# Ring matmuls of four middle images moved to split float32r operands, with the high and low halves made on ScalarE and GpSimd

A Trainium2 kernel in raw Bass, reviewed for correctness before it was run.

## The reference

~~~python
import numpy as np
import jax
import jax.numpy as jnp
def _softmax(x, axis=-1):
    return jax.nn.softmax(x, axis=axis)
def _gelu(x):
    return jax.nn.gelu(x, approximate=True)
def _silu(x):
    return jax.nn.silu(x)
def _sigmoid(x):
    return jax.nn.sigmoid(x)
def _layernorm(x, axis=-1, eps=1e-05):
    m = jnp.mean(x, axis=axis, keepdims=True)
    v = jnp.var(x, axis=axis, keepdims=True)
    return (x - m) / jnp.sqrt(v + eps)
def _scatter_add(tgt, idx, src, axis=0):
    return tgt.at[idx].add(src)
def _segment_sum(src, seg, n):
    return jax.ops.segment_sum(src, seg, n)
kernel_name = 'mk_conv_preact_d1_conv_nchw128_r4_928f8c'
def setup_inputs(seed: int=0):
    np.random.seed(seed)
    _w = jnp.asarray
    def _rec_inputs():
        import jax
        import jax.numpy as jnp
        _gk = jax.random.key(seed)
        x = -7.109e-05 + 0.9999 * jax.random.normal(jax.random.fold_in(_gk, 1), (8, 32, 64, 64), jnp.float32)
        return x
    x = _rec_inputs()
    def _L0_conv_setup():
        import jax, jax.numpy as jnp
        import numpy as np
        B, C, H, W = (8, 32, 64, 64)
        KERNELS = [1, 3, 5]
        def _dwconv(x, w, k):
            return jax.lax.conv_general_dilated(x, w, window_strides=(1, 1), padding=[(k // 2, k // 2), (k // 2, k // 2)], dimension_numbers=('NCHW', 'OIHW', 'NCHW'), feature_group_count=x.shape[1])
        key = jax.random.key(seed)
        ks = jax.random.split(key, 5)
        x = jax.random.normal(ks[0], (B, C, H, W), jnp.float32)
        w1 = jax.random.normal(ks[1], (4 * C, 1, 1, 1), jnp.float32) * 0.2
        w3 = jax.random.normal(ks[2], (4 * C, 1, 3, 3), jnp.float32) * 0.1
        w5 = jax.random.normal(ks[3], (4 * C, 1, 5, 5), jnp.float32) * 0.05
        w_proj = jax.random.normal(ks[4], (4 * C, 12 * C, 1, 1), jnp.float32) * 0.02
        return {'x': x, 'w1': w1, 'w3': w3, 'w5': w5, 'w_proj': w_proj}
    _L0_conv_all = _L0_conv_setup()
    _L0_conv_in = {k: v for k, v in _L0_conv_all.items() if k in ('w1', 'w3', 'w5', 'w_proj')}
    del _L0_conv_all
    return {'x': x, 'L0_conv_w1': _L0_conv_in['w1'], 'L0_conv_w3': _L0_conv_in['w3'], 'L0_conv_w5': _L0_conv_in['w5'], 'L0_conv_w_proj': _L0_conv_in['w_proj']}
def reference(x, L0_conv_w1, L0_conv_w3, L0_conv_w5, L0_conv_w_proj):
    import jax
    import jax.numpy as jnp
    def _L0_conv_ref(x, w1, w3, w5, w_proj):
        import jax, jax.numpy as jnp
        import numpy as np
        B, C, H, W = (8, 32, 64, 64)
        KERNELS = [1, 3, 5]
        def _dwconv(x, w, k):
            return jax.lax.conv_general_dilated(x, w, window_strides=(1, 1), padding=[(k // 2, k // 2), (k // 2, k // 2)], dimension_numbers=('NCHW', 'OIHW', 'NCHW'), feature_group_count=x.shape[1])
        xd = jnp.concatenate([x[:, :, 0::2, 0::2], x[:, :, 0::2, 1::2], x[:, :, 1::2, 0::2], x[:, :, 1::2, 1::2]], axis=1)
        feats = jnp.concatenate([_dwconv(xd, w1, 1), _dwconv(xd, w3, 3), _dwconv(xd, w5, 5)], axis=1)
        y = jnp.einsum('bchw,oc->bohw', feats, w_proj[:, :, 0, 0])
        c = y.shape[1] // 4
        ll, lh, hl, hh = jnp.split(y, 4, axis=1)
        out = jnp.zeros((y.shape[0], c, y.shape[2] * 2, y.shape[3] * 2), y.dtype)
        out = out.at[:, :, 0::2, 0::2].set(ll).at[:, :, 0::2, 1::2].set(lh).at[:, :, 1::2, 0::2].set(hl).at[:, :, 1::2, 1::2].set(hh)
        return out
    def _gn(v, G=32, eps=1e-05):
        B_, C_, H_, W_ = v.shape
        g = v.reshape(B_, G, C_ // G, H_, W_)
        m = jnp.mean(g, axis=(2, 3, 4), keepdims=True)
        s = jnp.var(g, axis=(2, 3, 4), keepdims=True)
        return ((g - m) / jnp.sqrt(s + eps)).reshape(v.shape)
    def _ln_c(v, eps=1e-06):
        m = jnp.mean(v, axis=1, keepdims=True)
        s = jnp.var(v, axis=1, keepdims=True)
        return (v - m) / jnp.sqrt(s + eps)
    def _ln_t(v, eps=1e-05):
        m = jnp.mean(v, axis=-1, keepdims=True)
        s = jnp.var(v, axis=-1, keepdims=True)
        return (v - m) / jnp.sqrt(s + eps)
    def _to_tokens(v):
        B_, C_, H_, W_ = v.shape
        return v.reshape(B_, C_, H_ * W_).transpose(0, 2, 1)
    def _from_tokens(t, like):
        B_, C_, H_, W_ = like.shape
        return t.transpose(0, 2, 1).reshape(B_, C_, H_, W_)
    x = x + _L0_conv_ref(_gn(x), L0_conv_w1, L0_conv_w3, L0_conv_w5, L0_conv_w_proj)
    return x
_drawn_inputs = setup_inputs
def setup_inputs(seed=0):
    import zlib
    import numpy as np
    out = dict(_drawn_inputs(seed))
    spreads = {}
    factors = {}
    for name, (base, spread) in spreads.items():
        noise = np.random.default_rng([zlib.crc32(name.encode()), seed]).standard_normal(out[name].shape)
        drawn = base * np.exp(spread * noise) if base else spread * noise
        out[name] = jnp.asarray(drawn.astype(out[name].dtype))
    for name, factor in factors.items():
        out[name] = (out[name] * factor).astype(out[name].dtype)
    return out
~~~

## The kernel before

This version passed the check below.

~~~python
from contextlib import ExitStack
import concourse.bass as bass
from concourse import mybir
ALU = mybir.AluOpType
ACT = mybir.ActivationFunctionType
F32 = mybir.dt.float32
F32R = mybir.dt.float32r
B, C, H, W = 8, 32, 64, 64
PH, PW = H // 2, W // 2
P = 4 * C
HALF = P // 2
PAIRS = B // 2
EPS = 1e-5
BANK_ROWS = 512 // PW
BANKS = PH // BANK_ROWS
PITCH = PW + 2
G_ROWS = PH + 4
G_SIZE = G_ROWS * PITCH + 4
S_SIZE = PH * PITCH + 4
INNER = [(0, 0)] + [(dy, dx) for dy in (-1, 0, 1) for dx in (-1, 0, 1) if (dy, dx) != (0, 0)]
RING = [(dy, dx) for dy in range(-2, 3) for dx in range(-2, 3) if max(abs(dy), abs(dx)) == 2]
EXTRA = [(1, 2), (-1, 2), (1, -2)]
EXTRA_OF = {0: EXTRA}
POOL_TAPS = [(0, 2), (-2, -2), (-2, 2), (2, -2), (2, 2), (-2, -1), (2, 1)]
POOL_N = [5, 5, 5, 6, 6, 6, 6, 6]
POOL_OF = [POOL_TAPS[:n] for n in POOL_N]
DVE_FIRST = (0, -2)
DVE_OF = [[DVE_FIRST] + [t for t in RING if t not in POOL_OF[b] + EXTRA_OF.get(b, []) + [DVE_FIRST]]
          for b in range(B)]
PE_TAPS = INNER + EXTRA
N_INNER, N_PE = len(INNER), len(PE_TAPS)
N_PROD = [len(taps) - 1 for taps in POOL_OF]
PROD_SIZE = max((PH - abs(dy)) * (PW - abs(dx)) for taps in POOL_OF for dy, dx in taps[1:])
LATE = (0, 1)
ADD_X_AT = [(4, 2), (6, 2), (7, 4)]
N_PADS = 7
PRODS = 10
TOP = BANK_ROWS + 1
WARM = (2, 2)
SUMS = 3
SLOTS = 4
def products_before(b):
    return sum(N_PROD[:b])
def steps_before(b):
    return sum(len(DVE_OF[n]) - 1 for n in range(b))
def w5_col(tap):
    return (tap[0] + 2) * 5 + tap[1] + 2
W3_AT, W1_AT = 25, 34
N_COEF = 35
def w3_col(tap):
    return W3_AT + (tap[0] + 1) * 3 + tap[1] + 1
def span(d, lo, hi):
    return max(lo, -d), min(hi, PH - d)
def build(nc, x, w1, w3, w5, wp, out):
    with ExitStack() as ctx:
        def sb(name, shape, dt):
            return ctx.enter_context(nc.sbuf_tensor(name, shape, dt))
        def ps(name, shape):
            return ctx.enter_context(nc.psum_tensor(name, shape, F32))
        def sem(name):
            return ctx.enter_context(nc.semaphore(name))
        X = sb("X", [P, PAIRS, PH, W], F32)
        Y = sb("Y", [P, 2, PH, PW, 2], F32)
        G = sb("G", [P, SLOTS, G_SIZE], F32)
        HI = sb("HI", [P, SLOTS, S_SIZE], F32R)
        LO = sb("LO", [P, SLOTS, S_SIZE], F32R)
        RING_SUM = sb("RING_SUM", [P, SUMS, PH, PW], F32)
        PROD = sb("PROD", [P, PRODS, PROD_SIZE], F32)
        F = sb("F", [P, 2, PH * PW], F32)
        wp_sb = sb("wp_sb", [P, 3 * P], F32)
        w_sb = sb("w_sb", [P, N_COEF], F32)
        coef = sb("coef", [P, N_COEF], F32)
        wpT = sb("wpT", [P, 3, P], F32)
        weff = sb("weff", [P, N_PE, P], F32)
        whi = sb("whi", [P, N_PE, P], F32R)
        wlo = sb("wlo", [P, N_PE, P], F32R)
        ident = sb("ident", [P, P], F32)
        ident_ph = sb("ident_ph", [P, P], F32)
        wp_ph = sb("wp_ph", [P, 3, P], F32)
        avg = sb("avg", [P, P], F32)
        mhalf = sb("mhalf", [P, PAIRS], F32)
        st = sb("st", [P, PAIRS, 4, 6], F32)
        agg = sb("agg", [P, PAIRS, 2], F32)
        dev = sb("dev", [P, PAIRS], F32)
        dev2 = sb("dev2", [P, PAIRS], F32)
        vare = sb("vare", [P, PAIRS], F32)
        rstd = sb("rstd", [P, PAIRS], F32)
        nbias = sb("nbias", [P, PAIRS], F32)
        YP = ps("YP", [P, 2, PH * PW])
        ACC = ps("ACC", [P, PH, PW])
        WT_PS = ps("WT_PS", [P, 512])
        SMALL = ps("SMALL", [P, 512])
        COEF_PS = SMALL[:, 0:N_COEF]
        COMB = [bank[:, 40:40 + 2 * PAIRS].rearrange("p (t s) -> p t s", s=2) for bank in (SMALL, SMALL, WT_PS, WT_PS)]
        x_loaded = [sem(f"x_loaded{t}") for t in range(PAIRS)]
        x_top = sem("x_top")
        wp_loaded, w_loaded = sem("wp_loaded"), sem("w_loaded")
        const_step, pads_zero = sem("const_step"), sem("pads_zero")
        permuted, g_top, hi_top = sem("permuted"), sem("g_top"), sem("hi_top")
        wt_ready, coef_ready = sem("wt_ready"), sem("coef_ready")
        wpT_ready, coef_copied = sem("wpT_ready"), sem("coef_copied")
        w5_scaled, weff_step = sem("w5_scaled"), sem("weff_step")
        whi_ready, wlo_ready, extra_ready = sem("whi_ready"), sem("wlo_ready"), sem("extra_ready")
        extra_low_ready = sem("extra_low_ready")
        bn_done, agg_done, comb_done = sem("bn_done"), sem("agg_done"), sem("comb_done")
        stat_step, rstd_done, stats_ready = sem("stat_step"), sem("rstd_done"), sem("stats_ready")
        stat_step_in = sem("stat_step_in")
        g_ready, hi_ready = sem("g_ready"), sem("hi_ready")
        neg_ready = sem("neg_ready")
        lo_ready = [sem(f"lo_ready{b}") for b in range(B)]
        first_prod, prod_ready, prod_added = sem("first_prod"), sem("prod_ready"), sem("prod_added")
        acc_step, late_done, f_ready = sem("acc_step"), sem("late_done"), sem("f_ready")
        last_bank = sem("last_bank")
        inner_done, conv_done, y_copied = sem("inner_done"), sem("conv_done"), sem("y_copied")
        half_added, last_added, stored = sem("half_added"), sem("last_added"), sem("stored")
        row_added = [sem(f"row_added{t}") for t in range(PAIRS - 1)]
        def image(tile, b, at, rows):
            size = rows * PITCH
            return tile[:, b % SLOTS, at:at + size].rearrange("p (r c) -> p r c", c=PITCH)
        def g_image(b, r0=0, r1=PH):
            return image(G, b, (2 + r0) * PITCH, r1 - r0)[:, :, 2:PITCH]
        def g_tap(b, tap, full=False):
            dy, dx = tap
            v = image(G, b, (2 + dy) * PITCH + 2 + dx, PH)[:, :, 0:PW]
            (r0, r1), (c0, c1) = ((0, PH), (0, PW)) if full else (span(dy, 0, PH), span(dx, 0, PW))
            return v[:, r0:r1, c0:c1]
        def part(tile, tap):
            (r0, r1), (c0, c1) = span(tap[0], 0, PH), span(tap[1], 0, PW)
            return tile[:, r0:r1, c0:c1]
        def prod(b, k):
            (r0, r1), (c0, c1) = span(POOL_OF[b][k + 1][0], 0, PH), span(POOL_OF[b][k + 1][1], 0, PW)
            return PROD[:, (products_before(b) + k) % PRODS, 0:(r1 - r0) * (c1 - c0)].rearrange("p (r c) -> p r c", c=c1 - c0)
        def s_image(tile, b, r0=0, r1=PH):
            return image(tile, b, r0 * PITCH, r1 - r0)[:, :, 2:PITCH]
        def of5(tap):
            return coef[:, w5_col(tap):w5_col(tap) + 1]
        block = ctx.enter_context(nc.Block())
        def load_x(eng, t, s, r0, r1):
            for par in range(2):
                for i in range(2):
                    p0 = HALF * par + C * i
                    src = x[2 * t + par].rearrange("c (h i) w -> i c h w", i=2)[i]
                    eng.dma_start(X[p0:p0 + C, t, r0:r1, :], src[:, r0:r1, :]).then_inc(s, 16)
        @block.sync
        def _(sp):
            load_x(sp, 0, x_top, 0, PH // 2)
            load_x(sp, 0, x_loaded[0], PH // 2, PH)
            for t in range(1, PAIRS):
                load_x(sp, t, x_loaded[t], 0, PH)
            def store(b, r0, r1):
                t, par = b // 2, b % 2
                for i in range(2):
                    p0 = HALF * par + C * i
                    dst = out[b].rearrange("c (h i) w -> i c h w", i=2)[i]
                    sp.dma_start(dst[:, r0:r1, :], X[p0:p0 + C, t, r0:r1, :]).then_inc(stored, 16)
            for t in range(PAIRS - 1):
                sp.wait_ge(row_added[t], 16)
                store(2 * t, 0, PH)
                store(2 * t + 1, 0, PH)
            for half in range(2):
                sp.wait_ge(half_added, half + 1)
                store(B - 2, half * BANK_ROWS, (half + 1) * BANK_ROWS)
            for half in range(2):
                sp.wait_ge(last_added, 2 * half + 2)
                store(B - 1, half * BANK_ROWS, (half + 1) * BANK_ROWS)
            sp.wait_ge(stored, 16 * (2 * B + 4))
        @block.gpsimd
        def _(pool):
            pool.memset(ident[:, :], 0.0).then_inc(const_step, 1)
            pool.memset(avg[:, :], 0.0).then_inc(const_step, 1)
            pool.wait_ge(const_step, 2)
            pool.affine_select(out=ident[:, :], in_=ident[:, :], compare_op=ALU.not_equal, fill=1.0,
                               base=0, pattern=[[-1, P]], channel_multiplier=1).then_inc(const_step, 1)
            pool.affine_select(out=avg[:, :], in_=avg[:, :], compare_op=ALU.not_equal, fill=0.5,
                               base=0, pattern=[[-1, P]], channel_multiplier=1).then_inc(const_step, 1)
            a = avg[:, :].rearrange("p (b i c) -> p b i c", b=2, i=2)
            for i in range(2):
                pool.wait_ge(const_step, 4 + i)
                pool.affine_select(out=a[:, :, i, :], in_=a[:, :, i, :], compare_op=ALU.not_equal, fill=0.5,
                                   base=-C * (1 - i), pattern=[[-HALF, 2], [-1, C]],
                                   channel_multiplier=1).then_inc(const_step, 1)
            pool.memset(mhalf[:, :], -0.5).then_inc(const_step, 1)
            for tile in (HI, LO):
                v = tile[:, :, 0:PH * PITCH].rearrange("p b (r c) -> p b r c", c=PITCH)
                pool.memset(v[:, :, :, 0:2].bitcast(F32), 0.0).then_inc(pads_zero, 1)
                pool.memset(tile[:, :, PH * PITCH:S_SIZE].bitcast(F32), 0.0).then_inc(pads_zero, 1)
            v = G[:, :, 0:G_ROWS * PITCH].rearrange("p b (r c) -> p b r c", c=PITCH)
            pool.memset(v[:, :, 2:PH + 2, 0:2], 0.0).then_inc(pads_zero, 1)
            pool.memset(G[:, :, 0:2 * PITCH], 0.0).then_inc(pads_zero, 1)
            pool.memset(G[:, :, (PH + 2) * PITCH:G_SIZE], 0.0).then_inc(pads_zero, 1)
            def inv_std(n, a, b):
                pool.wait_ge(const_step, 7)
                pool.wait_ge(stat_step, n)
                pool.tensor_tensor(rstd[:, a:b], vare[:, a:b], mhalf[:, a:b], ALU.pow).then_inc(rstd_done, 1)
            def sum_ring(b):
                pool.wait_ge(hi_ready, b + 1)
                if b == 0:
                    pool.tensor_tensor(s_image(LO, b), g_image(b), s_image(HI, b).bitcast(F32),
                                       ALU.subtract).then_inc(lo_ready[0], 1)
                else:
                    pool.wait_ge(pads_zero, N_PADS)
                    pool.wait_ge(neg_ready, b)
                    at, size = 2 * PITCH + 2, PH * PITCH - 2
                    pool.dma_start(LO[:, b % SLOTS, 2:2 + size], G[:, b % SLOTS, at:at + size],
                                   accum_op=ALU.add).then_inc(lo_ready[b], 16)
                pool.wait_ge(first_prod, b + 1)
                for k in range(N_PROD[b]):
                    pool.wait_ge(prod_ready, products_before(b) + k + 1)
                    if k > 0:
                        pool.wait_ge(prod_added, products_before(b) + k)
                    dst = part(RING_SUM[:, b % SUMS, :, :], POOL_OF[b][k + 1])
                    pool.tensor_tensor(dst, dst, prod(b, k), ALU.add).then_inc(prod_added, 1)
                    if (b, k) in ADD_X_AT:
                        add_x(ADD_X_AT.index((b, k)))
            def add_x(t):
                pool.wait_ge(y_copied, 4 * (t + 1))
                pool.dma_start(X[:, t, :, :].rearrange("p h w -> p (h w)"),
                               Y[:, t % 2, :, :, :].rearrange("p h w j -> p (h w j)"),
                               accum_op=ALU.add).then_inc(row_added[t], 16)
            inv_std(1, 0, 1)
            pool.wait_ge(extra_ready, 1)
            pool.tensor_tensor(wlo[:, N_INNER:N_PE, :], weff[:, N_INNER:N_PE, :],
                               whi[:, N_INNER:N_PE, :].bitcast(F32), ALU.subtract).then_inc(extra_low_ready, 1)
            pool.wait_ge(whi_ready, 1)
            pool.tensor_tensor(wlo[:, 0:N_INNER, :], weff[:, 0:N_INNER, :],
                               whi[:, 0:N_INNER, :].bitcast(F32), ALU.subtract).then_inc(wlo_ready, 1)
            sum_ring(0)
            inv_std(2, 1, 2)
            for b in range(1, B):
                sum_ring(b)
                if b == 1:
                    inv_std(3, 2, PAIRS)
            pool.wait_ge(y_copied, 2 * (B - 1))
            for half in range(2):
                rows = slice(half * BANK_ROWS, (half + 1) * BANK_ROWS)
                xr = X[0:HALF, PAIRS - 1, rows, :].rearrange("p h w -> p (h w)")
                yr = Y[0:HALF, (PAIRS - 1) % 2, rows, :, :].rearrange("p h w j -> p (h w j)")
                pool.tensor_tensor(xr, xr, yr, ALU.add).then_inc(half_added, 1)
        @block.scalar
        def _(act):
            act.dma_start(wp_sb[:, :], wp.rearrange("o c a b -> o (c a b)")).then_inc(wp_loaded, 16)
            act.dma_start(w_sb[:, 0:W3_AT], w5.rearrange("c a h w -> c (a h w)")).then_inc(w_loaded, 16)
            act.dma_start(w_sb[:, W3_AT:W1_AT], w3.rearrange("c a h w -> c (a h w)")).then_inc(w_loaded, 16)
            act.dma_start(w_sb[:, W1_AT:N_COEF], w1.rearrange("c a h w -> c (a h w)")).then_inc(w_loaded, 16)
            act.wait_ge(wt_ready, 1)
            for k in range(3):
                act.activation(wpT[:, k, :].rearrange("p (j i o) -> p j i o", j=2, i=2),
                               WT_PS[:, k * P:(k + 1) * P].rearrange("p (i j o) -> p j i o", j=2, i=2),
                               ACT.Copy).then_inc(wpT_ready, 1)
            act.wait_ge(wpT_ready, 3)
            act.wait_ge(coef_copied, 1)
            def scale_w5(n0, n1):
                for n in range(n0, n1):
                    act.activation(weff[:, n, :], wpT[:, 2, :], ACT.Copy,
                                   scale=of5(PE_TAPS[n])).then_inc(w5_scaled, 1)
            scale_w5(0, N_PE)
            act.wait_ge(w5_scaled, N_PE)
            act.activation(whi[:, N_INNER:N_PE, :], weff[:, N_INNER:N_PE, :], ACT.Copy).then_inc(extra_ready, 1)
            def normalise(b, r0, r1, done):
                if b >= SLOTS:
                    act.wait_ge(f_ready, b - SLOTS + 1)
                    act.wait_ge(lo_ready[b - SLOTS], 16 if b > SLOTS else 1)
                t, p0 = b // 2, HALF * (b % 2)
                rows = X[p0:p0 + HALF, t, r0:r1, :].rearrange("p h (w j) -> p h w j", j=2)
                for j in range(2):
                    act.activation(g_image(b, r0, r1)[HALF * j:HALF * (j + 1)], rows[:, :, :, j], ACT.Identity,
                                   bias=nbias[p0:p0 + HALF, t:t + 1],
                                   scale=rstd[p0:p0 + HALF, t:t + 1]).then_inc(done, 1)
            def split(b):
                act.wait_ge(g_ready, 2 * b + 2)
                if b >= SLOTS:
                    act.wait_ge(inner_done, b - SLOTS + 1)
                act.activation(s_image(HI, b), g_image(b), ACT.Copy).then_inc(hi_ready, 1)
                act.wait_ge(hi_ready, b + 1)
                act.activation(s_image(LO, b), s_image(HI, b).bitcast(F32), ACT.Copy,
                               scale=-1.0).then_inc(neg_ready, 1)
            def products(b):
                if b - SUMS in LATE:
                    act.wait_ge(f_ready, b - SUMS + 1)
                elif b > SUMS:
                    act.wait_ge(acc_step, steps_before(b - SUMS) + 1)
                act.activation(RING_SUM[:, b % SUMS, :, :], g_tap(b, POOL_OF[b][0], True), ACT.Copy,
                               scale=of5(POOL_OF[b][0])).then_inc(first_prod, 1)
                for k in range(N_PROD[b]):
                    if products_before(b) + k >= PRODS:
                        act.wait_ge(prod_added, products_before(b) + k - PRODS + 1)
                    act.activation(prod(b, k), g_tap(b, POOL_OF[b][k + 1]), ACT.Copy,
                                   scale=of5(POOL_OF[b][k + 1])).then_inc(prod_ready, 1)
            def copy_y(b):
                act.wait_ge(conv_done, b + 1)
                if b >= 4:
                    act.wait_ge(row_added[b // 2 - 2], 16)
                p0 = HALF * (b % 2)
                for j in range(2):
                    act.activation(Y[p0:p0 + HALF, b // 2 % 2, :, :, j],
                                   YP[HALF * j:HALF * (j + 1), b % 2, :].rearrange("p (h w) -> p h w", w=PW),
                                   ACT.Copy).then_inc(y_copied, 1)
            act.wait_ge(pads_zero, N_PADS)
            act.wait_ge(stats_ready, 1)
            normalise(0, 0, TOP, g_top)
            act.wait_ge(g_top, 2)
            act.activation(s_image(HI, 0, 0, TOP), g_image(0, 0, TOP), ACT.Copy).then_inc(hi_top, 1)
            normalise(0, TOP, PH, g_ready)
            act.wait_ge(g_ready, 2)
            act.activation(s_image(HI, 0, TOP, PH), g_image(0, TOP, PH), ACT.Copy).then_inc(hi_ready, 1)
            products(0)
            for b in range(1, B):
                if b >= 3:
                    copy_y(b - 3)
                if b in (2, 4):
                    act.wait_ge(stats_ready, b // 2 + 1)
                normalise(b, 0, PH, g_ready)
                split(b)
                products(b)
            copy_y(B - 3)
            copy_y(B - 2)
        @block.vector
        def _(dve):
            def permute(dst, src):
                dve.tensor_copy(dst.rearrange("p (j i c) -> p j i c", j=2, i=2),
                                src.rearrange("p (i j c) -> p j i c", i=2, j=2)).then_inc(permuted, 1)
            dve.wait_ge(const_step, 4)
            permute(ident_ph[:, :], ident[:, :])
            dve.wait_ge(wp_loaded, 16)
            for k in range(3):
                permute(wp_ph[:, k, :], wp_sb[:, k * P:(k + 1) * P])
            dve.wait_ge(coef_ready, 1)
            dve.tensor_copy(coef[:, :], COEF_PS).then_inc(coef_copied, 1)
            def bn(t, q0=0, q1=4):
                for q in range(q0, q1):
                    if t == 0 and q == 0:
                        dve.wait_ge(x_top, 64)
                    elif t == 0 and q == 2 or q == 0:
                        dve.wait_ge(x_loaded[t], 64)
                    rows = X[:, t, q * PH // 4:(q + 1) * PH // 4, :].rearrange("p h w -> p (h w)")
                    dve.bn_stats(st[:, t, q, :], rows).then_inc(bn_done, 1)
            def aggregate(t):
                dve.wait_ge(bn_done, 4 * t + 4)
                dve.bn_aggr(agg[:, t, :], st[:, t, :, :].rearrange("p q s -> p (q s)")).then_inc(agg_done, 1)
            def variance(n, a, b):
                dve.wait_ge(comb_done, n)
                dve.tensor_tensor(dev[:, a:b], agg[:, a:b, 0], COMB[a][:, a:b, 0], ALU.subtract).then_inc(stat_step_in, 1)
                dve.wait_ge(stat_step_in, 2 * n - 1)
                dve.tensor_tensor(dev2[:, a:b], dev[:, a:b], dev[:, a:b], ALU.mult).then_inc(stat_step_in, 1)
                dve.wait_ge(stat_step_in, 2 * n)
                dve.scalar_tensor_tensor(vare[:, a:b], dev2[:, a:b], EPS, COMB[a][:, a:b, 1],
                                         ALU.add, ALU.add).then_inc(stat_step, 1)
            def bias(n, a, b):
                dve.wait_ge(rstd_done, n)
                dve.scalar_tensor_tensor(nbias[:, a:b], COMB[a][:, a:b, 0], -1.0, rstd[:, a:b],
                                         ALU.mult, ALU.mult).then_inc(stats_ready, 1)
            def add_w3(*taps):
                for n in taps:
                    dve.wait_ge(w5_scaled, n + 1)
                    dve.scalar_tensor_tensor(weff[:, n, :], wpT[:, 1, :], coef[:, w3_col(INNER[n]):w3_col(INNER[n]) + 1],
                                             weff[:, n, :], ALU.mult, ALU.add).then_inc(weff_step, 1)
            dve.wait_ge(wpT_ready, 3)
            dve.wait_ge(coef_copied, 1)
            bn(0, 0, 2)
            add_w3(0, 1, 2)
            bn(0, 2, 4)
            aggregate(0)
            add_w3(3, 4)
            variance(1, 0, 1)
            add_w3(5, 6)
            bias(1, 0, 1)
            add_w3(7, 8)
            dve.scalar_tensor_tensor(weff[:, 0, :], wpT[:, 0, :], coef[:, W1_AT:W1_AT + 1],
                                     weff[:, 0, :], ALU.mult, ALU.add).then_inc(weff_step, 1)
            dve.wait_ge(weff_step, N_INNER + 1)
            dve.tensor_copy(whi[:, 0:N_INNER, :], weff[:, 0:N_INNER, :]).then_inc(whi_ready, 1)
            bn(1)
            def add_tap(b, k):
                tap, last = DVE_OF[b][k], len(DVE_OF[b]) - 1
                steps, f_image = steps_before(b), F[:, b % 2, :].rearrange("p (h w) -> p h w", w=PW)
                if k > 0:
                    dve.wait_ge(acc_step, steps + k)
                if k == 0 and b in LATE:
                    if b > 0:
                        dve.wait_ge(f_ready, b)
                    dve.wait_ge(g_ready, 2 * b + 2)
                    dve.tensor_scalar(ACC[:, :, :], g_tap(b, tap, True), of5(tap), None,
                                      ALU.mult).then_inc(acc_step, 1)
                elif k == 0:
                    dve.wait_ge(f_ready, b)
                    dve.wait_ge(prod_added, products_before(b + 1))
                    dve.scalar_tensor_tensor(ACC[:, :, :], g_tap(b, tap, True), of5(tap), RING_SUM[:, b % SUMS, :, :],
                                             ALU.mult, ALU.add).then_inc(acc_step, 1)
                elif k < last:
                    dve.scalar_tensor_tensor(part(ACC, tap), g_tap(b, tap), of5(tap), part(ACC, tap),
                                             ALU.mult, ALU.add).then_inc(acc_step, 1)
                elif b in LATE:
                    dve.scalar_tensor_tensor(part(ACC, tap), g_tap(b, tap), of5(tap), part(ACC, tap),
                                             ALU.mult, ALU.add).then_inc(late_done, 1)
                    dve.wait_ge(late_done, LATE.index(b) + 1)
                    if b >= 2:
                        dve.wait_ge(conv_done, b - 1)
                    dve.wait_ge(prod_added, products_before(b + 1))
                    dve.tensor_tensor(f_image, ACC[:, :, :], RING_SUM[:, b % SUMS, :, :], ALU.add).then_inc(f_ready, 1)
                else:
                    if b >= 2:
                        dve.wait_ge(conv_done, b - 1)
                    dve.scalar_tensor_tensor(f_image, g_tap(b, tap, True), of5(tap), ACC[:, :, :],
                                             ALU.mult, ALU.add).then_inc(f_ready, 1)
            between = {(0, 0): lambda: aggregate(1), (0, 2): lambda: (bn(2), aggregate(2)), (0, 3): lambda: variance(2, 1, 2),
                       (0, 4): lambda: bn(3), (0, 6): lambda: aggregate(3), (0, 5): lambda: bias(2, 1, 2),
                       (0, 7): lambda: variance(3, 2, PAIRS), (1, 5): lambda: bias(3, 2, PAIRS)}
            for b in range(B):
                for k in range(len(DVE_OF[b])):
                    add_tap(b, k)
                    if (b, k) in between:
                        between[b, k]()
            for half in range(2):
                dve.wait_ge(last_bank, half + 1)
                r0 = half * BANK_ROWS
                for j in range(2):
                    xr = X[HALF:P, PAIRS - 1, r0:r0 + BANK_ROWS, :].rearrange("p h (w j) -> p h w j", j=2)[:, :, :, j]
                    yr = YP[HALF * j:HALF * (j + 1), 1, r0 * PW:(r0 + BANK_ROWS) * PW].rearrange("p (h w) -> p h w", w=PW)
                    dve.tensor_tensor(xr, yr, xr, ALU.add).then_inc(last_added, 1)
        @block.tensor
        def _(pe):
            pe.wait_ge(const_step, 4)
            for k in range(3):
                pe.wait_ge(permuted, k + 2)
                mm = nc.tensor.transpose(WT_PS[:, k * P:(k + 1) * P], wp_ph[:, k, :], ident[:, :])
            mm.then_inc(wt_ready, 1)
            pe.wait_ge(w_loaded, 48)
            nc.tensor.matmul(COEF_PS, ident_ph[:, :], w_sb[:, :],
                             start=True, stop=True).then_inc(coef_ready, 1)
            def combine(n, a, b):
                pe.wait_ge(const_step, 6)
                pe.wait_ge(agg_done, b)
                nc.tensor.matmul(COMB[a][:, a:b, :].rearrange("p t s -> p (t s)"), avg[:, :],
                                 agg[:, a:b, :].rearrange("p t s -> p (t s)"),
                                 start=True, stop=True).then_inc(comb_done, 1)
            def tap_matmuls(b, n, w, tile, start=False, banks=range(BANKS)):
                dy, dx = PE_TAPS[n]
                c0, c1 = (0, PW) if abs(dx) < 2 else span(dx, 0, PW)
                for bank in banks:
                    r0, r1 = span(dy, bank * BANK_ROWS, (bank + 1) * BANK_ROWS)
                    src = image(tile, b, (r0 + dy) * PITCH + 2 + dx, r1 - r0)[:, :, c0:c1]
                    dst = YP[:, b % 2, r0 * PW:r1 * PW].rearrange("p (r c) -> p r c", c=PW)[:, :, c0:c1]
                    mm = nc.tensor.matmul(dst, w[:, n, :], src, start=start, stop=False, skip_group_check=True)
                return mm
            def high(b):
                if b == 0:
                    for bank, rows_ready in enumerate([hi_top, hi_ready]):
                        pe.wait_ge(rows_ready, 1)
                        for n in range(N_INNER):
                            tap_matmuls(b, n, whi, HI, start=(n == 0), banks=[bank])
                    combine(2, 1, 2)
                    pe.wait_ge(wlo_ready, 1)
                else:
                    pe.wait_ge(hi_ready, b + 1)
                    if b >= 2:
                        pe.wait_ge(y_copied, 2 * (b - 1))
                    for n in range(N_INNER):
                        tap_matmuls(b, n, whi, HI, start=(n == 0))
                if b == 1:
                    combine(3, 2, PAIRS)
                for n in range(N_INNER):
                    tap_matmuls(b, n, wlo, HI)
            def low(b):
                pe.wait_ge(lo_ready[b], 16 if b > 0 else 1)
                for n in range(N_INNER):
                    mm = tap_matmuls(b, n, whi, LO)
                extra = EXTRA_OF.get(b, [])
                if extra:
                    pe.wait_ge(extra_low_ready, 1)
                for tap in extra:
                    n = PE_TAPS.index(tap)
                    tap_matmuls(b, n, whi, HI)
                    tap_matmuls(b, n, wlo, HI)
                    mm = tap_matmuls(b, n, whi, LO)
                mm.then_inc(inner_done, 1)
            def ring(b):
                pe.wait_ge(f_ready, b + 1)
                for bank in range(BANKS):
                    cols = slice(bank * 512, (bank + 1) * 512)
                    mm = nc.tensor.matmul(YP[:, b % 2, cols], wpT[:, 2, :], F[:, b % 2, cols],
                                          start=False, stop=True, skip_group_check=True)
                    if b == B - 1:
                        mm.then_inc(last_bank, 1)
                if b < B - 1:
                    mm.then_inc(conv_done, 1)
            def keep_warm():
                nc.tensor.matmul(YP[:, 0, 0:3 * P], ident[:, :], wp_ph[:, :, :].rearrange("p k o -> p (k o)"),
                                 start=True, stop=True)
            for _ in range(WARM[0]):
                keep_warm()
            combine(1, 0, 1)
            for _ in range(WARM[1]):
                keep_warm()
            pe.wait_ge(whi_ready, 1)
            for b in range(B):
                high(b)
                if b > 0:
                    ring(b - 1)
                low(b)
            ring(B - 1)
_INS = ["x", "L0_conv_w1", "L0_conv_w3", "L0_conv_w5", "L0_conv_w_proj"]
def kernel(**inputs):
    import numpy as _np
    import concourse.bacc as _bacc
    from concourse import mybir as _mybir
    from concourse.bass_utils import run_bass_kernel_spmd as _run
    nc = _bacc.Bacc("TRN2", target_bir_lowering=False, num_devices=1)
    arrays, args = {}, []
    for name in _INS:
        a = _np.ascontiguousarray(inputs[name])
        arrays[f"in_{name}_dram"] = a
        args.append(nc.dram_tensor(f"in_{name}_dram", a.shape, _mybir.dt.from_np(a.dtype), kind="ExternalInput").ap())
    args.append(nc.dram_tensor("out_dram", (B, C, H, W), F32, kind="ExternalOutput").ap())
    build(nc, *args)
    r = _run(nc, [arrays], core_ids=[0])
    return r.results[0]["out_dram"]
~~~

## The change

For images 3 to 6 the last projection of the ring sum stops being a plain fp32 matmul. `F` and the w5 block of the projection are each split into a float32r high part and a float32r remainder, and three float32r products (high·high, low·high, high·low) accumulate into the same YP banks. ScalarE makes `FH` and `w5hi`, GpSimd makes `FL` and `w5lo`, and new semaphores `f_high`, `f_low`, `w5hi_ready` and `w5lo_ready` tie them to TensorE. This should cut TensorE time in `ring` at close to fp32 accuracy, using the split already used for `HI`/`LO` and `whi`/`wlo`.

~~~diff
--- before.py
+++ after.py
@@ -38,8 +38,9 @@
 TOP = BANK_ROWS + 1
 WARM = (2, 2)
 SUMS = 3
 SLOTS = 4
+SPLIT_F = (3, 4, 5, 6)
 def products_before(b):
     return sum(N_PROD[:b])
 def steps_before(b):
     return sum(len(DVE_OF[n]) - 1 for n in range(b))
@@ -66,8 +67,12 @@
         LO = sb("LO", [P, SLOTS, S_SIZE], F32R)
         RING_SUM = sb("RING_SUM", [P, SUMS, PH, PW], F32)
         PROD = sb("PROD", [P, PRODS, PROD_SIZE], F32)
         F = sb("F", [P, 2, PH * PW], F32)
+        FH = sb("FH", [P, PH * PW], F32R)
+        FL = sb("FL", [P, PH * PW], F32R)
+        w5hi = sb("w5hi", [P, P], F32R)
+        w5lo = sb("w5lo", [P, P], F32R)
         wp_sb = sb("wp_sb", [P, 3 * P], F32)
         w_sb = sb("w_sb", [P, N_COEF], F32)
         coef = sb("coef", [P, N_COEF], F32)
         wpT = sb("wpT", [P, 3, P], F32)
@@ -110,8 +115,10 @@
         lo_ready = [sem(f"lo_ready{b}") for b in range(B)]
         first_prod, prod_ready, prod_added = sem("first_prod"), sem("prod_ready"), sem("prod_added")
         acc_step, late_done, f_ready = sem("acc_step"), sem("late_done"), sem("f_ready")
         last_bank = sem("last_bank")
+        f_high, f_low = sem("f_high"), sem("f_low")
+        w5hi_ready, w5lo_ready = sem("w5hi_ready"), sem("w5lo_ready")
         inner_done, conv_done, y_copied = sem("inner_done"), sem("conv_done"), sem("y_copied")
         half_added, last_added, stored = sem("half_added"), sem("last_added"), sem("stored")
         row_added = [sem(f"row_added{t}") for t in range(PAIRS - 1)]
         def image(tile, b, at, rows):
@@ -225,12 +232,21 @@
             pool.tensor_tensor(wlo[:, 0:N_INNER, :], weff[:, 0:N_INNER, :],
                                whi[:, 0:N_INNER, :].bitcast(F32), ALU.subtract).then_inc(wlo_ready, 1)
             sum_ring(0)
             inv_std(2, 1, 2)
+            def low_f(b):
+                pool.wait_ge(f_high, SPLIT_F.index(b) + 1)
+                pool.tensor_tensor(FL[:, :], F[:, b % 2, :], FH[:, :].bitcast(F32), ALU.subtract).then_inc(f_low, 1)
             for b in range(1, B):
                 sum_ring(b)
                 if b == 1:
                     inv_std(3, 2, PAIRS)
+                    pool.wait_ge(w5hi_ready, 1)
+                    pool.tensor_tensor(w5lo[:, :], wpT[:, 2, :], w5hi[:, :].bitcast(F32),
+                                       ALU.subtract).then_inc(w5lo_ready, 1)
+                if b - 2 in SPLIT_F:
+                    low_f(b - 2)
+            low_f(B - 2)
             pool.wait_ge(y_copied, 2 * (B - 1))
             for half in range(2):
                 rows = slice(half * BANK_ROWS, (half + 1) * BANK_ROWS)
                 xr = X[0:HALF, PAIRS - 1, rows, :].rearrange("p h w -> p (h w)")
@@ -294,8 +310,11 @@
                 for j in range(2):
                     act.activation(Y[p0:p0 + HALF, b // 2 % 2, :, :, j],
                                    YP[HALF * j:HALF * (j + 1), b % 2, :].rearrange("p (h w) -> p h w", w=PW),
                                    ACT.Copy).then_inc(y_copied, 1)
+            def high_f(b):
+                act.wait_ge(f_ready, b + 1)
+                act.activation(FH[:, :], F[:, b % 2, :], ACT.Copy).then_inc(f_high, 1)
             act.wait_ge(pads_zero, N_PADS)
             act.wait_ge(stats_ready, 1)
             normalise(0, 0, TOP, g_top)
             act.wait_ge(g_top, 2)
@@ -304,16 +323,22 @@
             act.wait_ge(g_ready, 2)
             act.activation(s_image(HI, 0, TOP, PH), g_image(0, TOP, PH), ACT.Copy).then_inc(hi_ready, 1)
             products(0)
             for b in range(1, B):
+                if b - 3 in SPLIT_F:
+                    high_f(b - 3)
                 if b >= 3:
                     copy_y(b - 3)
                 if b in (2, 4):
                     act.wait_ge(stats_ready, b // 2 + 1)
                 normalise(b, 0, PH, g_ready)
                 split(b)
                 products(b)
+                if b == 1:
+                    act.activation(w5hi[:, :], wpT[:, 2, :], ACT.Copy).then_inc(w5hi_ready, 1)
+            high_f(B - 3)
             copy_y(B - 3)
+            high_f(B - 2)
             copy_y(B - 2)
         @block.vector
         def _(dve):
             def permute(dst, src):
@@ -473,8 +498,20 @@
                     tap_matmuls(b, n, wlo, HI)
                     mm = tap_matmuls(b, n, whi, LO)
                 mm.then_inc(inner_done, 1)
             def ring(b):
+                if b in SPLIT_F:
+                    pe.wait_ge(w5lo_ready, 1)
+                    pe.wait_ge(f_high, SPLIT_F.index(b) + 1)
+                    for w, f in ((w5hi, FH), (w5lo, FH), (w5hi, FL)):
+                        if f is FL:
+                            pe.wait_ge(f_low, SPLIT_F.index(b) + 1)
+                        for bank in range(BANKS):
+                            cols = slice(bank * 512, (bank + 1) * 512)
+                            mm = nc.tensor.matmul(YP[:, b % 2, cols], w[:, :], f[:, cols],
+                                                  start=False, stop=f is FL, skip_group_check=True)
+                    mm.then_inc(conv_done, 1)
+                    return
                 pe.wait_ge(f_ready, b + 1)
                 for bank in range(BANKS):
                     cols = slice(bank * 512, (bank + 1) * 512)
                     mm = nc.tensor.matmul(YP[:, b % 2, cols], wpT[:, 2, :], F[:, b % 2, cols],
~~~

## The check

The check is the build for the chip, then a run in the instruction-level simulator with its race detector on. The run must end, and the outputs must be finite and agree with the reference within bounds. The ways it can end:

A. it passes
B. a data race: two accesses to the same memory (SBUF, PSUM or DRAM) that nothing orders, a PSUM bank conflict among them
C. a semaphore race: a wait that different increments can meet, or an increment or clear that is not ordered with a wait and can change what the wait sees
D. deadlock or hang: instructions wait on each other for ever, whether the build finds the cycle, the simulator stops, or the run times out
E. NaN or inf turns up in an output or on the way
F. wrong values: finite, but they differ from the reference by more than the check allows
G. a read of memory that was never written or still holds another tile's data, or an access out of bounds
H. the build refuses the kernel: no space, an operand or instruction that the hardware rules do not allow, or a check of the builder such as low-precision accumulation
I. the chip stops the program with an error

## The review, before the run

**Order of waits across Pool, PE and ACT (highest risk).** `ring(b)` for b in 3..6 now depends on Pool through `pe.wait_ge(f_low, SPLIT_F.index(b) + 1)`. Pool already waits on results of `ring` through `add_x`, so each `low_f` must precede any `add_x` that needs its image.

- `add_x(0)` runs at (4,2) and needs `y_copied` 4, which is images 0 and 1. Neither is split, so it is safe.
- `add_x(1)` runs at (6,2) and needs `y_copied` 8, up to `copy_y(3)`. That needs `ring(3)` and `f_low` 1. `low_f(3)` runs at Pool b=5, before `sum_ring(6)`, so it is safe.
- `add_x(2)` runs at (7,4). `N_PROD[7]` is 5, so k=4 exists and the call sits inside `sum_ring(7)`. It waits for `y_copied` >= 12.

`copy_y` gives two increments per image, so 12 needs `copy_y(5)`. That call starts with `act.wait_ge(conv_done, b + 1)`, which is 6. The sixth `conv_done` comes from the last FL matmul of `ring(5)`, after a wait for `f_low` >= 3. The third `f_low` comes from `low_f(5)`. Pool issues it through `if b - 2 in SPLIT_F: low_f(b - 2)` at b=7, after `sum_ring(7)` returns.

The cycle is: Pool in `add_x(2)` waits for ACT `copy_y(5)`, ACT waits for PE `ring(5)`, PE waits for Pool `low_f(5)`, and `low_f(5)` is queued behind `add_x(2)`. No other instruction increments `f_low`. Before the change `ring(5)` needed only `f_ready`, so the same `add_x` place was fine.

**Whether execution gets that far.** `low_f(4)` follows `sum_ring(6)` and needs `high_f(4)`, which opens ACT's b=7. `products(7)` needs `prod_added` up to 32+4-10+1 = 27, which is `products_before(6)`, so ACT passes it. `high_f(5)` needs `f_ready` 6, which DVE can reach because image 5 needs only `conv_done` 4. All engines then arrive at the cycle. DVE's image 7 also stalls on `conv_done` 6.

**FH, one buffer.** `high_f(b+1)` follows `copy_y(b)` on ACT. `copy_y(b)` waited for `conv_done` b+1, and that comes after both PE reads and, through `f_low`, Pool's read. Safe.

**FL, one buffer.** `low_f(b+1)` waits for `f_high`, which ACT raises only after `copy_y(b)` has seen `ring(b)` complete. Safe.

**F, two slots.** DVE rewrites a slot after `dve.wait_ge(conv_done, b - 1)`. For a split image that count implies ACT's and Pool's reads are finished. Safe.

**w5hi and w5lo.** Each is written once. PE waits for `w5lo_ready`, which follows `w5hi_ready`. `wpT` is complete by `wpT_ready` 3. Safe.

**Semaphores.** `f_high` has only ACT as producer and `f_low` only Pool, with monotone counts 1..4. No competing increments were found.

**PSUM.** The three products use `start=False` into the group opened by `high(b)`, 512 fp32 per bank. `copy_y` still reads after `conv_done`. The Trainium skill's PSUM page says a matmul without the first-matmul flag adds where the written bit is set, and the inner taps have set it. Safe.

**Space and dtypes.** The SBUF total is about 196,000 bytes per partition, against roughly 208 KiB usable by the skill's SBUF page. The float32r writes and the `.bitcast(F32)` reads copy the existing `HI`/`LO` pattern.

**Numerics.** Only the low·low product is dropped, as in the inner taps. This is not a concern.

The place that deserves the least trust is `low_f(b - 2)` placed after `sum_ring(b)` at b=7, against `(7, 4)` in `ADD_X_AT`.

Chances: A 3%, B 2%, C 1%, D 91%, E 0.5%, F 1%, G 0.5%, H 1%, I 0%.

Forecast: D.

## The result

The version deadlocked.

~~~text
DeadlockException: Deadlock detected!
simulate(): machine quiescent with 45 timeline(s) still parked — deadlock:
  core 0 I-1231: parked on DeviceAcquire { device: Engine { engine: PE, component: WAIT_STAGE }, role: OTHER, parts: DeviceParts { mask: 65535, mode: 0 } }
  core 0 I-1231: parked on SemWait { wait: SyncWait { sync_type: semaphore, id: 148, ant_name: Some("f_low"), wait_mode: sem_ge_imm, wait_value: Some(3), wait_reg: None }, receive_overhead_ns: 29 }
  core 0 I-1232: parked on DeviceAcquire { device: Engine { engine: PE, component: WAIT_STAGE }, role: OTHER, parts: DeviceParts { mask: 65535, mode: 0 } }
  core 0 I-1234: parked on DeviceAcquire { device: Engine { engine: PE, component: WAIT_STAGE }, role: OTHER, parts: DeviceParts { mask: 65535, mode: 0 } }
  core 0 I-1235: parked on DeviceAcquire { device: Engine { engine: PE, component: WAIT_STAGE }, role: OTHER, parts: DeviceParts { mask: 65535, mode: 0 } }
  core 0 I-1236: parked on DeviceAcquire { device: Engine { engine: PE, component: WAIT_STAGE }, role: OTHER, parts: DeviceParts { mask: 65535, mode: 0 } }
  core 0 I-1237: parked on DeviceAcquire { device: Engine { engine: PE, component: WAIT_STAGE }, role: OTHER, parts: DeviceParts { mask: 65535, mode: 0 } }
  core 0 I-1238: parked on DeviceAcquire { device: Engine { engine: PE, component: WAIT_STAGE }, role: OTHER, parts: DeviceParts { mask: 65535, mode: 0 } }
  core 0 I-1239: parked on DeviceAcquire { device: Engine { engine: PE, component: WAIT_STAGE }, role: OTHER, parts: DeviceParts { mask: 65535, mode: 0 } }
  core 0 I-1249: parked on DeviceAcqu
~~~

## The repair

A later version passed the same check. Against the failing version:

~~~diff
--- before.py
+++ after.py
@@ -40,6 +40,8 @@
 SUMS = 3
 SLOTS = 4
 SPLIT_F = (3, 4, 5, 6)
+HIGH_F_AT = {(5, 1): 3, (6, 0): 4, (7, 0): 5}
+LOW_F_AT = {(4, 3): 3, (5, 3): 4, (6, 3): 5}
 def products_before(b):
     return sum(N_PROD[:b])
 def steps_before(b):
@@ -243,8 +245,6 @@
                     pool.wait_ge(w5hi_ready, 1)
                     pool.tensor_tensor(w5lo[:, :], wpT[:, 2, :], w5hi[:, :].bitcast(F32),
                                        ALU.subtract).then_inc(w5lo_ready, 1)
-                if b - 2 in SPLIT_F:
-                    low_f(b - 2)
             low_f(B - 2)
             pool.wait_ge(y_copied, 2 * (B - 1))
             for half in range(2):
@@ -302,6 +302,8 @@
                         act.wait_ge(prod_added, products_before(b) + k - PRODS + 1)
                     act.activation(prod(b, k), g_tap(b, POOL_OF[b][k + 1]), ACT.Copy,
                                    scale=of5(POOL_OF[b][k + 1])).then_inc(prod_ready, 1)
+                    if (b, k) in HIGH_F_AT:
+                        high_f(HIGH_F_AT[b, k])
             def copy_y(b):
                 act.wait_ge(conv_done, b + 1)
                 if b >= 4:
@@ -324,8 +326,6 @@
             act.activation(s_image(HI, 0, TOP, PH), g_image(0, TOP, PH), ACT.Copy).then_inc(hi_ready, 1)
             products(0)
             for b in range(1, B):
-                if b - 3 in SPLIT_F:
-                    high_f(b - 3)
                 if b >= 3:
                     copy_y(b - 3)
                 if b in (2, 4):
@@ -335,7 +335,6 @@
                 products(b)
                 if b == 1:
                     act.activation(w5hi[:, :], wpT[:, 2, :], ACT.Copy).then_inc(w5hi_ready, 1)
-            high_f(B - 3)
             copy_y(B - 3)
             high_f(B - 2)
             copy_y(B - 2)
@@ -430,9 +429,14 @@
             between = {(0, 0): lambda: aggregate(1), (0, 2): lambda: (bn(2), aggregate(2)), (0, 3): lambda: variance(2, 1, 2),
                        (0, 4): lambda: bn(3), (0, 6): lambda: aggregate(3), (0, 5): lambda: bias(2, 1, 2),
                        (0, 7): lambda: variance(3, 2, PAIRS), (1, 5): lambda: bias(3, 2, PAIRS)}
+            def low_f(b):
+                dve.wait_ge(f_high, SPLIT_F.index(b) + 1)
+                dve.tensor_tensor(FL[:, :], F[:, b % 2, :], FH[:, :].bitcast(F32), ALU.subtract).then_inc(f_low, 1)
             for b in range(B):
                 for k in range(len(DVE_OF[b])):
                     add_tap(b, k)
+                    if (b, k) in LOW_F_AT:
+                        low_f(LOW_F_AT[b, k])
                     if (b, k) in between:
                         between[b, k]()
             for half in range(2):
~~~

## Which parts matter

Each of these was run through the same check:

- the repair without its part at lines 246 to 247 (from `if b - 2 in SPLIT_F:`) of the failing version: failed with a data race ("RaceCondition: Single-core race (core 0) / WRITE(FL) without proper synchronization with prior op READ(FL) which is PE instruction #292, but this WRITE is only synchronized with PE instructions through #233. / Prior Instruction I-1105 :  PE Matmult wait:S[f_low]>=1 out=[dt.float32@YP_set+1024:[[2048, 128], [1, 512]]] in=[dt.float32r@FL_set:[[1024, 128], [1, 512]], dt.float32r@w5hi_set:[[128, 128], [1, 128]]] start_tensor_calc=False stop_tensor_calc=True tile_size=(128, 128) tile_position=(0, 0) ")
- the repair without its part at lines 327 to 328 (from `if b - 3 in SPLIT_F:`) of the failing version: failed with a data race ("RaceCondition: Single-core race (core 0) / WRITE(FH) without proper synchronization with prior op WRITE(FH) which is Activation instruction #84, but this WRITE is only synchronized with Activation instructions through #79. / Prior Instruction I-426 : ACT Activation wait:S[f_ready]>=4 out=[dt.float32r@FH_set:[[1024, 128], [1, 1024]]] in=[dt.float32@F_set+1024:[[2048, 128], [1, 1024]], 0, 1, 0] func=ActivationFunctionType.Copy  update:S[f_high]++1")
- the repair without its part at lines 338 to 338 (from `high_f(B - 3)`) of the failing version: failed with a data race ("RaceCondition: Single-core race (core 0) / WRITE(FH) without proper synchronization with prior op WRITE(FH) which is Activation instruction #109, but this WRITE is only synchronized with Activation instructions through #105. / Prior Instruction I-477 : ACT Activation wait:S[f_ready]>=6 out=[dt.float32r@FH_set:[[1024, 128], [1, 1024]]] in=[dt.float32@F_set+1024:[[2048, 128], [1, 1024]], 0, 1, 0] func=ActivationFunctionType.Copy  update:S[f_high]++1")
- only the part of the repair at lines 43 to 43 (from `def products_before(b):`) of the failing version: deadlocked, as before
- only the part of the repair at lines 246 to 247 (from `if b - 2 in SPLIT_F:`) of the failing version: deadlocked, as before
- only the part of the repair at lines 327 to 328 (from `if b - 3 in SPLIT_F:`) of the failing version: deadlocked, as before

## Why

**The fault.** `ring(5)` on TensorE now needs a GpSimd result. On GpSimd, that result is queued behind an instruction that itself needs `ring(5)` to have finished.

**Code order on each engine:**

- **Pool, trip b=7:** `sum_ring(7)` runs first. `N_PROD[7]` is 5, so its loop reaches k=4. After that add, `(7, 4)` in `ADD_X_AT` calls `add_x(2)`, which waits with `pool.wait_ge(y_copied, 4 * (t + 1))`, a count of 12. Only after `sum_ring(7)` returns does `if b - 2 in SPLIT_F:` reach `low_f(5)`, the third increment of `f_low`.
- **ACT, after its loop:** `high_f(B - 3)` runs, then `copy_y(B - 3)`. `copy_y` gives two increments per image, so 12 needs `copy_y(5)`. It starts with `act.wait_ge(conv_done, b + 1)`, a count of 6.
- **PE, trip b=6:** `high(6)`, then `ring(5)`. The sixth `conv_done` follows its FL matmuls. They stand behind `pe.wait_ge(f_low, SPLIT_F.index(b) + 1)`, a count of 3.

So Pool waits for ACT, ACT for PE, and PE for a Pool instruction that comes later in Pool's own stream.

The tool shows the PE link: I-1231 is parked on `f_low` with `wait_value: Some(3)`. Only `ring` waits on `f_low`, and 3 is image 5. The Pool and ACT waits are not in the visible part of the message; the code supplies them.

Earlier trips are free of the cycle. `add_x(1)` at (6,2) needs image 3, and `low_f(3)` stands at the end of Pool's trip 5. `add_x(0)` needs only images 0 and 1, which are not split.

**What the repair does.** It makes `low_f` for images 3, 4 and 5 a VectorE instruction, placed by `LOW_F_AT`, and deletes the Pool call. `low_f(5)` now follows `add_tap(6, 3)`. DVE gets there once `prod_added` reaches `products_before(7)`, 32, which `sum_ring(6)` supplies. It also needs `f_high` 3. Neither depends on `add_x(2)`, so PE can finish `ring(5)`. This cures the fault, because `ring(5)` no longer needs a Pool instruction that stands behind `add_x(2)`.

`low_f(B - 2)` stays on Pool after `add_x(2)`. That is harmless, since `add_x(2)` needs nothing past image 5.

**What the runs decide:**

- Adding the two tables alone still deadlocks. Nothing reads them yet.
- Deleting only the Pool call still deadlocks. By the code, the one call left that raises `f_low` is then `low_f(B - 2)`, which stands behind `add_x(1)` on Pool and waits for `f_high` 4, so it cannot come before `ring(3)` has finished.
- Deleting only `if b - 3 in SPLIT_F:` still deadlocks. By the code, `high_f(3)` is then missing and `copy_y(3)` cannot pass.
- Keeping any one of the old calls beside the new ones gives a race on `FL` or `FH`, because the same half is then written twice. Those deletions must go with the new sites.

**What stays open.** No run keeps the old `high_f` sites and moves only `low_f`. By reading, the old sites are not part of the cycle, and `HIGH_F_AT` makes the high halves of images 3 to 5 earlier; not run. Keeping `low_f` on Pool but issuing `low_f(5)` ahead of `add_x(2)` should also break the cycle; not run.

## On a chip

Yes: the same kernel would hang on a chip, because the cycle consists of semaphore waits in in-order instruction streams and nothing in it belongs to the checker. This rests on the code and on the Trainium skill's page "Debugging Trainium Hangs", which lists an unsatisfiable set of semaphore waits among the causes of a hang; no hardware run is shown.

## The review in hindsight

The forecast was right, and the review named the actual cycle. The deciding step was to take each `add_x` in turn, turn its `y_copied` count (4, 8, 12) into the last image it needs, and compare that image's `low_f` with the `add_x` in Pool's stream. The first two passed. The third gave "`low_f(5)` is queued behind `add_x(2)`".

The review checked that `N_PROD[7]` is 5, so that `(7, 4)` really fires inside `sum_ring(7)`. It also checked that no other instruction raises `f_low`.

It then showed that execution gets that far, using the `prod_added` count of 27 for ACT and `conv_done` 4 for DVE's image 5. That ruled out an earlier stop. The wait it predicted for `ring(5)`, `f_low` >= 3, is the one the tool printed for I-1231. No real flaw is visible in its trace.

## What to carry to other kernels

When work is added to an engine as a new producer for another engine, list every wait already in that engine's stream and check that none placed before the new instruction needs what the new instruction feeds. Do this with counts for each trip: here the first two `add_x` calls were safe and only the third closed the cycle. When a producer is moved to another place or engine, delete the old call as well; the runs that kept one beside the new one ended in races on `FL` or `FH`.
